# A change to a kernel

A Trainium2 kernel in raw Bass. Each change is traced through the code before it is run; then its result is given, and at the end why.

## The inputs

From the reference program:

~~~python
kernel_name = 'mk_gnn_resnorm_d4_gnn_r16_7f1e6d'
~~~

The reference program's inputs, by name, type and shape:

~~~text
x: float32 [3125, 256]
src: int32 [103125]
dst: int32 [103125]
edge_type_32: int32 [103125]
edge_weight: float32 [103125]
edge_weight1: float32 [103125, 1]
node_vec: float32 [3125]
L0_gnn_Wq: float32 [256, 256]
L0_gnn_bq: float32 [256]
L0_gnn_Wk: float32 [256, 256]
L0_gnn_bk: float32 [256]
L0_gnn_Wv: float32 [256, 256]
L0_gnn_bv: float32 [256]
L0_gnn_Wskip: float32 [256, 256]
L0_gnn_bskip: float32 [256]
L0_gnn_gamma: float32 [256]
L0_gnn_beta: float32 [256]
L1_gnn_bases: float32 [8, 256, 256]
L1_gnn_w_comp: float32 [32, 8]
L2_gnn_fc1_w: float32 [256, 256]
L2_gnn_attn_l1: float32 [8, 32]
L2_gnn_attn_r1: float32 [8, 32]
L2_gnn_bias1: float32 [256]
L2_gnn_fc2_w: float32 [256, 256]
L2_gnn_attn_l2: float32 [1, 256]
L2_gnn_attn_r2: float32 [1, 256]
L2_gnn_bias2: float32 [256]
L2_gnn_wb0: float32 [256, 256]
L2_gnn_bb0: float32 [256]
L2_gnn_wb1: float32 [256, 512]
L2_gnn_bb1: float32 [256]
L3_gnn_gat_w: float32 [256, 256]
L3_gnn_gat_a_src: float32 [4, 64]
L3_gnn_gat_a_tgt: float32 [4, 64]
L3_gnn_gat_b: float32 [256]
L3_gnn_ln_local_g: float32 [256]
L3_gnn_ln_local_b: float32 [256]
L3_gnn_ln_global_g: float32 [256]
L3_gnn_ln_global_b: float32 [256]
L3_gnn_ln2_g: float32 [256]
L3_gnn_ln2_b: float32 [256]
L3_gnn_in_proj_w: float32 [512, 256]
L3_gnn_conv_w: float32 [256, 4]
L3_gnn_conv_b: float32 [256]
L3_gnn_x_proj_w: float32 [48, 256]
L3_gnn_dt_proj_w: float32 [256, 16]
L3_gnn_dt_proj_b: float32 [256]
L3_gnn_A_log: float32 [256, 16]
L3_gnn_D_param: float32 [256]
L3_gnn_out_proj_w: float32 [256, 256]
L3_gnn_wl: float32 [256, 256]
L3_gnn_wg: float32 [256, 256]
L3_gnn_ff1_w: float32 [512, 256]
L3_gnn_ff1_b: float32 [512]
L3_gnn_ff2_w: float32 [256, 512]
L3_gnn_ff2_b: float32 [256]
~~~

## The kernel

This version passes the check below. Parts that the changes do not touch are left out, as marked.

~~~python
from contextlib import ExitStack
import concourse.bass as bass
from concourse import mybir
F32 = mybir.dt.float32
I32 = mybir.dt.int32
BF16 = mybir.dt.bfloat16
ALU = mybir.AluOpType
ACT = mybir.ActivationFunctionType
X = mybir.AxisListType.X
P = 128
N = 3125
E = 103125
F = 256
T = (N + P - 1) // P
# ... lines 15 to 22 left out
S = 8
# ... lines 24 to 29 left out
CHUNKS_MAX = 2 * ((E + E // P + (RUN - 1) * T) // RUN + T + 1)
FAR = 1.0e6
LOW = -1.0e30
# ... lines 33 to 37 left out
    def add(self, ins):
        ins.then_inc(self.sem, 1)
        self.n += 1
    def wait(self):
        self.eng.wait_ge(self.sem, self.base + self.n)
    def do(self, ins):
        self.add(ins)
        self.wait()
# ... lines 46 to 48 left out
def over_slots(ap, n):
    return ap.unsqueeze(1).to_broadcast([ap.shape[0], n, ap.shape[1]])
def over_dims(ap, n):
    return ap.unsqueeze(len(ap.shape)).to_broadcast(list(ap.shape) + [n])
# ... lines 53 to 59 left out
    return nc.Fori(first, end, engines=(eng.engine,), head_slot={eng.engine: 0})
# ... lines 61 to 65 left out
        def sb(name, shape, dt=F32):
            return ctx.enter_context(nc.sbuf_tensor(name, shape, dt))
        names = ["e_pads", "e_loaded", "e_iota", "e_steps", "e_casts", "e_hot0", "e_hot1", "e_summed0", "e_summed1",
                 "e_zeroed", "e_hist", "e_counts", "e_packed", "e_runs", "e_stored"]
        sems = {n[2:]: nc.alloc_semaphore(n) for n in names}
        hot, summed = [sems["hot0"], sems["hot1"]], [sems["summed0"], sems["summed1"]]
# ... lines 72 to 112 left out
            st = Steps(v, sems["steps"])
# ... lines 114 to 160 left out
            pe.wait_ge(sems["steps"], 1)
# ... lines 162 to 177 left out
        def sb(name, shape, dt=F32):
            return ctx.enter_context(nc.sbuf_tensor(name, shape, dt))
        names = ["n_pad", "n_degrees", "n_loaded", "n_iota", "n_steps", "n_starts", "n_stored", "n_reloaded", "n_keys",
                 "n_keys_stored", "n_info", "n_scattered", "n_limits", "n_signs", "n_placed"]
        sems = {n[2:]: nc.alloc_semaphore(n) for n in names}
# ... lines 183 to 237 left out
            st = Steps(v, sems["steps"])
# ... lines 239 to 310 left out
        def sb(name, shape, dt=F32):
            return ctx.enter_context(nc.sbuf_tensor(name, shape, dt))
        names = ["f_loaded", "f_steps", "f_zero", "f_pad", "f_iota"]
        sems = {n[2:]: nc.alloc_semaphore(n) for n in names}
        first = sb("f_first", [1, T], I32)
# ... lines 316 to 352 left out
            st = Steps(v, sems["steps"])
# ... lines 354 to 363 left out
            st.add(v.tensor_scalar(kp["ident"][:], f1[:], f2[:], None, ALU.is_equal))
# ... lines 365 to 378 left out
            st.do(v.tensor_copy(kp["sched"][:, COUNT, 0:T], per[:, 0, :]))
# ... lines 380 to 383 left out
                st.do(v.tensor_copy(kp["sched"][:, k, 1:T + 1], cum[:, k, :]))
            st.do(v.tensor_tensor(cum[:, RECORDS, :], cum[:, RECORDS, :], cum[:, USES, :], ALU.subtract))
            st.do(v.tensor_copy(kp["sched"][:, TAILS, 1:T + 1], cum[:, RECORDS, :]))
            st.do(v.scalar_tensor_tensor(kp["sched"][:, CODE, 1:T + 1], cum[:, USES, :], float(1 << TAIL_BITS),
                                         cum[:, RECORDS, :], ALU.mult, ALU.add))
            st.do(v.tensor_scalar(kp["sched"][:, WORD, 1:T + 1], kp["sched"][:, CODE, 1:T + 1], COUNT_BITS, None,
                                  ALU.logical_shift_left))
            st.add(v.tensor_tensor(kp["sched"][:, WORD, 1:T], kp["sched"][:, WORD, 1:T], kp["sched"][:, COUNT, 1:T],
                                   ALU.bitwise_or))
            st.do(v.tensor_scalar(more[:], per[:, 1, :], float(-AT_ONCE), 0.0, ALU.add, ALU.max))
            st.do(v.tensor_tensor_scan(cum_more[:], more[:], zero[:], 0.0, ALU.add, ALU.add))
            st.add(v.tensor_copy(kp["sched"][:, MORE, 1:T + 1], cum_more[:]))
            st.add(v.tensor_scalar(has_more[:], more[:], 1.0, 0.0, ALU.min, ALU.add, accum_out=long_tiles[:]))
            st.wait()
            st.add(v.tensor_copy(kp["sched"][:, MORE_AT, T:T + 1], long_tiles[:]))
            st.do(v.tensor_tensor(more[:], more[:], cum_more[:], ALU.subtract))
            st.do(v.scalar_tensor_tensor(more[:], more[:], float(AT_ONCE), per[:, 1, :], ALU.add, ALU.subtract))
            st.do(v.tensor_tensor(kp["sched"][:, MORE_AT, 0:T], more[:], all_records[:], ALU.add))
            st.do(v.tensor_scalar(kp["sched"][:, LATER, 0:T], per[:, 0, :], -2.0, None, ALU.add))
            st.do(v.tensor_tensor(cum[:, USES, :], cum[:, USES, :], tile_no[:], ALU.subtract))
            st.do(v.scalar_tensor_tensor(kp["sched"][:, LATER_CODE, 1:T + 1], cum[:, USES, :], float(1 << TAIL_BITS),
                                         cum[:, RECORDS, :], ALU.mult, ALU.add))
    finish(nc, list(sems.values()))
def build_slots(nc, io, dr, kp, pr):
    with ExitStack() as ctx:
        def sb(name, shape, dt=F32):
            return ctx.enter_context(nc.sbuf_tensor(name, shape, dt))
# ... lines 411 to 413 left out
        sems = {n[2:]: nc.alloc_semaphore(n) for n in names}
# ... lines 415 to 443 left out
            st = Steps(v, sems["steps"])
# ... lines 445 to 520 left out
        def _(pool):
            nc.gpsimd.iota(slot_i[:], [[1, W]], base=0, channel_multiplier=0).then_inc(sems["numbers"], 1)
            pool.wait_ge(sems["tables"], 2 + AT_ONCE)
            for t in range(T):
# ... lines 525 to 529 left out
                for k in range(AT_ONCE):
                    first = kp["info"][:, t, 1:2] if k == 0 else starts[k][:, t:t + 1]
# ... lines 532 to 578 left out
        def _(pe):
            pe.wait_ge(pr["loaded"], 16 * LOADS)
            def turn(t):
                j = t % 2
                for k, tile in enumerate((pr["x"][:, t, :], kp["x"][:, t, :])):
                    if t > 1:
                        pe.wait_ge(sems["xt"], 2 * (t - 2) + k + 1)
                    if k:
                        pe.wait_ge(x_in[t], 16)
                    transposed(pe, ps_t[k][j], tile, kp["ident"][:]).then_inc(sems["turned"], 1)
# ... lines 589 to 621 left out
def transposed(pe, ps, tile, ident, parts=2):
    for k in range(parts):
        ins = pe.transpose(ps[:, k, :], tile[:, k * P:(k + 1) * P], ident)
# ... lines 625 to 628 left out
        ins = pe.matmul(out, lhs_t[:, k, :], weight[:, k, :], start=start and k == 0,
                        stop=stop and bias is None and k == parts - 1)
    if bias is not None:
        ins = pe.matmul(out, ones, bias, start=False, stop=stop)
# ... lines 633 to 640 left out
def normal_apply(v, st, sems, small, out, src, n, gain=None, offset=None):
    v.wait_ge(sems["root"], n)
    st.do(v.reciprocal(small[:, 10:11], small[:, 9:10]))
    ins = v.tensor_scalar(out, src, small[:, 6:7], small[:, 10:11], ALU.subtract, ALU.mult)
# ... lines 645 to 647 left out
        ins = v.tensor_tensor(out, out, offset, ALU.add)
# ... lines 649 to 652 left out
def tile_of(buf, t):
    if isinstance(t, int):
        return buf[:, t, :]
    return buf[:, bass.ds(t, 1), :].rearrange("p a f -> p (a f)")
# ... lines 657 to 670 left out
CHUNKS, RECORDS, USES, COUNT, CODE, TAILS, LATER, LATER_CODE, MORE, MORE_AT, WORD = range(11)
# ... lines 672 to 674 left out
TAIL_BUF = 2
class Visit:
# ... lines 677 to 685 left out
        self.before, self.pairs = code >> TAIL_BITS, count >> 1
        self.tails, self.tail = code & ((1 << TAIL_BITS) - 1), count & 1
        self.records = self.before + self.tails
        self.chunks = self.before + self.records
        self.chunks_end = self.chunks + count
    def uses(self, j, b):
        return self.tails if b == TAIL_BUF else self.before + j
    def chunk(self, j, b):
        return self.chunks + j * 2 + (0 if b == TAIL_BUF else b)
FIRST_BUF, SECOND = 3, 4
class Stay:
    def __init__(self, eng, kp, t):
        def read(row, least, most):
            return eng.value_load(kp["sched"][0:1, row, bass.ds(t, 1)], min_val=least, max_val=most)
        code = read(LATER_CODE, 0, (CHUNKS_MAX // 2 << TAIL_BITS) + T)
        later = read(LATER, 0, E // S + 2)
        self.t, self.later = t, code >> TAIL_BITS
# ... lines 703 to 730 stand in the diff
        with eng.Fori(0, w.pairs) as j:
            chunk(w, j, 0)
            chunk(w, j, 1)
# ... lines 734 to 742 left out
def edge_layer(nc, io, dr, kp, layer):
    cfg = LAYERS[layer]
    H, width, values, table = cfg["heads"], cfg["width"], cfg["values"], dr[cfg["table"]]
    D = F // H
    nxt, handed = NEXT.get(layer), HANDED.get(layer)
    weights, biases = PRODUCTS[layer]
    with ExitStack() as ctx:
        def sb(name, shape, dt=F32):
            return ctx.enter_context(nc.sbuf_tensor(f"{layer}_{name}", shape, dt))
# ... lines 752 to 756 left out
        index_in, extras_in, gathered, released = (
            [sem(f"{n}{b}") for b in range(3)] for n in ("index_in", "extras_in", "gathered", "released"))
        begun, folded = sem("begun"), sem("folded")
        pace, steps, logits_ready, probs_ready = sem("pace"), sem("steps"), sem("logits_ready"), sem("probs_ready")
        loaded, rows_ready, written, xt_ready = sem("loaded"), sem("rows_ready"), sem("written"), sem("xt_ready")
        turned, made, pre_gelu, gelu_done = sem("turned"), sem("made"), sem("pre_gelu"), sem("gelu_done")
        new_x, ended, summed, added = sem("new_x"), sem("ended"), sem("summed"), sem("added")
        probs_in = sem("probs_in")
        sems = {"stats": sem("stats"), "variance": sem("variance"), "root": sem("root")}
        index = [sb(f"index{b}", [P, S], I32) for b in range(3)]
        extras = [sb(f"extras{b}", [P, S]) for b in range(3)]
        rows = [sb(f"rows{b}", [P, S, width]) for b in range(3)]
# ... lines 769 to 771 left out
        acc = sb("acc", [P, H, D + 1]) if pe_sums else sb("acc", [P, F])
        work = [sb(f"work{b}", [P, S, H, D + 1]) for b in range(3)] if pe_sums else [sb("work", [P, S, F])] * 3
        red = None if pe_sums else sb("red", [P, F])
        dots = sb("dots", [P, S, F]) if layer == "conv" else None
        ps_prob = ctx.enter_context(nc.psum_tensor(f"{layer}_psprob", [P, 512], F32))
        if layer == "conv":
            own = ctx.enter_context(nc.psum_tensor("conv_psown", [P, 512], F32))[:, 0:F]
        else:
            own = sb("own", [P, 8])
        logit, logit2 = sb("logit", [P, S + 1, h]), sb("logit2", [P, S, h])
        prob = ps_prob[:, 0:(S + 1) * h].rearrange("p (s h) -> p s h", h=h)
        top, new_top, den, part = (sb(n, [P, h]) for n in ("top", "newtop", "den", "part"))
# ... lines 784 to 794 left out
        banks = [ctx.enter_context(nc.psum_tensor(f"{layer}_ps{k}", [P, 512], F32)) for k in range(5 if nxt else 2)]
# ... lines 796 to 798 left out
        else:
            ps_sum = [bank[:, 0:H * (D + 1)] for bank in banks]
        loads = 16 * (len(VECTORS[layer]) + len(weights) + len(biases))
        block = ctx.enter_context(nc.Block())
        per_head = "p s (h d) -> p s h d"
        as_heads = "p (h d) -> p h d"
# ... lines 805 to 807 left out
        def _(sp):
# ... lines 809 to 815 left out
            def load_record(w, a, b):
                u = w.uses(a, b)
                pair = (w.records + a).with_bounds(min_val=0, max_val=CHUNKS_MAX // 2)
                record = dr["slots"][bass.ds(pair * 2 + (0 if b == TAIL_BUF else b), 1)].rearrange("k p (w s) -> p (k w) s", s=S)
                sp.wait_ge(gathered[b], 16 + u * 16 * S)
                sp.sem_inc(pace, 1)
                sp.dma_start(index[b][:], record[:, 0, :].bitcast(I32)).then_inc(index_in[b], 16)
                sp.wait_ge(released[b], u + 1)
                sp.dma_start(extras[b][:], record[:, 1, :]).then_inc(extras_in[b], 16)
# ... lines 825 to 828 left out
        def _(pool):
# ... lines 830 to 833 left out
            def gather(w, a, b):
                u = w.uses(a, b)
                pool.wait_ge(index_in[b], (u + 1) * 16)
                pool.sem_inc(pace, 1)
                pool.wait_ge(released[b], u + 1)
                pool.sem_inc(pace, 1)
                for s in range(S):
                    pool.indirect_dma_start(
                        out=rows[b][:, s, :], out_offset=None, in_=table,
                        in_offset=bass.IndirectOffsetOnAxis(ap=index[b][:, s:s + 1], axis=0),
                        bounds_check=limit, oob_is_err=False).then_inc(gathered[b], 16)
# ... lines 845 to 866 left out
        def _(v):
# ... lines 868 to 884 left out
            def logits(st, w, a, b):
                u = w.uses(a, b)
                v.wait_ge(gathered[b], 16 + (u + 1) * 16 * S)
                v.wait_ge(extras_in[b], (u + 1) * 16)
                lg = logit[:, 0:S, :]
                if layer == "conv":
                    st.do(v.tensor_tensor(dots[:], rows[b][:, :, 0:F], over_slots(own[:], S), ALU.mult))
                    v.wait_ge(probs_in, w.chunk(a, b) + 1)
                    st.do(v.tensor_reduce(lg, dots[:].rearrange(per_head, h=H), X, ALU.add))
                else:
                    st.do(v.tensor_tensor(logit2[:], rows[b][:, :, F:F + H], over_slots(own[:, 0:H], S), ALU.add))
                    st.do(v.scalar_tensor_tensor(lg, logit2[:], 0.2, logit2[:], ALU.mult, ALU.max))
                st.do(v.tensor_tensor(lg, lg, over_dims(extras[b][:], H), ALU.add))
                st.do(v.tensor_reduce(new_top[:], lg.rearrange("p s h -> p h s"), X, ALU.max))
                st.do(v.tensor_tensor(new_top[:], new_top[:], top[:], ALU.max))
                st.add(v.tensor_tensor(lg, lg, over_slots(new_top[:], S), ALU.subtract))
                v.tensor_tensor(logit[:, S, :], top[:], new_top[:], ALU.subtract).then_inc(logits_ready, 1)
            def weigh(st, w, a, b):
                c = w.chunk(a, b)
                first, second = (isinstance(a, int) and b == k for k in range(2))
# ... lines 905 to 1006 left out
                def chunk(w, a, b):
                    st = new_steps(v, steps)
                    logits(st, w, a, b)
                    weigh(st, w, a, b)
                    assert st.n == PER, (layer, 0, st.n)
                    v.sem_inc(ended, 1)
# ... lines 1013 to 1032 left out
            def exp(w, a, b):
                act.wait_ge(logits_ready, w.chunk(a, b) + 1)
                act.activation(prob[:], logit[:], ACT.Exp, scale=float(D) ** -0.5 if layer == "conv" else 1.0
                               ).then_inc(probs_ready, 1)
                if pe_sums:
                    act.activation(work[b][:, :, :, D], logit[:, 0:S, :], ACT.Exp, scale=float(D) ** -0.5
                                   ).then_inc(probs_in, 1)
# ... lines 1040 to 1079 left out
            def sum_slots(w, a, b):
                pe.wait_ge(released[b], w.uses(a, b) + 2)
                pe.wait_ge(probs_in, w.chunk(a, b) + 2)
                pe.wait_ge(added, w.chunk(a, b) + (2 if b == TAIL_BUF else 1))
                for s in range(S):
                    ins = pe.matmul(ps_sum[min(b, 1)], ident, work[b][:, s, :, :].rearrange("p h d -> p (h d)"),
                                    start=s == 0, stop=s == S - 1)
                ins.then_inc(summed, 1)
# ... lines 1088 to 1126 left out
        bank = at // BANK
# ... lines 1128 to 1136 left out
        def sb(name, shape, dt=F32):
            return ctx.enter_context(nc.sbuf_tensor("c_" + name, shape, dt))
        names = ["iota", "made_iota", "record_in", "turned", "taken", "steps", "hot0", "hot1", "summed0", "summed1",
                 "counted", "freed", "stored0", "stored1", "pace"]
        sems = {n: nc.alloc_semaphore("c_" + n) for n in names}
        stored = [sems[f"stored{k}"] for k in range(2)]
        hot, summed = [sems["hot0"], sems["hot1"]], [sems["summed0"], sems["summed1"]]
        record = sb("record", [G, D8, 2, S])
# ... lines 1145 to 1152 left out
        bank = [ctx.enter_context(nc.psum_tensor(f"c_ps{k}", [P, 512], F32)) for k in range(8)]
# ... lines 1154 to 1163 left out
            def load_record(r):
                rows = dr["slots"][bass.ds(r * 2, 2) if not isinstance(r, int) else slice(0, 2)]
                for k in range(2):
                    sp.dma_start(record[:, :, k, :], rows[k].rearrange("(g d) w -> g d w", d=D8)[:, :, 2 * S:3 * S]
                                 ).then_inc(sems["record_in"], 16)
# ... lines 1169 to 1178 left out
            st = Steps(v, sems["steps"])
# ... lines 1180 to 1187 left out
                st = new_steps(v, sems["steps"])
# ... lines 1189 to 1281 left out
        def sb(name, shape, dt=F32):
            return ctx.enter_context(nc.sbuf_tensor("d_" + name, shape, dt))
# ... lines 1284 to 1286 left out
        sems = {n: nc.alloc_semaphore("d_" + n) for n in names}
# ... lines 1288 to 1297 left out
        pairs = [sb(f"pairs{k}", [P, NP]) for k in range(2)]
        logit = [sb(f"logit{k}", [P, NP]) for k in range(2)]
        room = kp["b"][:].rearrange("p t f -> p (t f)")
        weight = [room[:, k * NP:(k + 1) * NP] for k in range(2)]
        flipped = sb("flipped", [P, NP])
        top, lift = ([sb(f"{n}{k}", [P, 1]) for k in range(2)] for n in ("top", "lift"))
        minus_half = sb("minushalf", [P, 1])
        part, tmp = sb("part", [P, 1]), sb("tmp", [P, F])
# ... lines 1306 to 1310 left out
        bank = [ctx.enter_context(nc.psum_tensor(f"d_ps{k}", [P, 512], F32)) for k in range(7)]
# ... lines 1312 to 1365 left out
            st = Steps(v, sems["steps"])
# ... lines 1367 to 1373 left out
                v.tensor_scalar(diag[h % 2][:], kp["ident"][:], el[:, h:h + 1], None, ALU.mult
                                ).then_inc(sems["diag"], 1)
# ... lines 1376 to 1434 left out
            def weigh(t, half):
                at = slice(0, FIRST_EXP) if half == 0 else slice(FIRST_EXP, NP)
                act.wait_ge(sems["topped"], t + 1)
                if t > 1:
                    act.wait_ge(sems["flipped"], GROUPS * (t - 1))
                act.activation(weight[t % 2][:, at], logit[t % 2][:, at], ACT.Exp, bias=lift[t % 2][:]
                               ).then_inc(weights[half], 1)
# ... lines 1442 to 1528 left out
def layer_norm(v, st, sems, small, out, src, gain=None, offset=None):
# ... lines 1530 to 1532 left out
def relation_layer(nc, io, dr, kp):
    J, C = P // S, 2 * S
    HN, wide = 8, F + 16
    with ExitStack() as ctx:
        def sb(name, shape, dt=F32):
            return ctx.enter_context(nc.sbuf_tensor("rel_" + name, shape, dt))
# ... lines 1539 to 1543 left out
        indexed, gathered, spread, released = (
            [sem(f"{n}{b}") for b in range(3)] for n in ("indexed", "gathered", "spread", "released"))
# ... lines 1546 to 1549 left out
        taken, summed, steps, folded = sem("taken"), sem("summed"), sem("steps"), sem("folded")
        new_x, turned, xt_ready, made = sem("new_x"), sem("turned"), sem("xt_ready"), sem("made")
        rows_ready, written, pace, pace_pe = sem("rows_ready"), sem("written"), sem("pace"), sem("pace_pe")
        sems = {"stats": sem("stats"), "variance": sem("variance"), "root": sem("root")}
        bases = sb("bases", [P, BASES, 2, F])
        comp = sb("comp", [P, 4 * BASES])
        record, words = sb("record", [C, J, 3 * S]), sb("words", [C, 3, P])
# ... lines 1557 to 1559 left out
        rows = [sb(f"rows{b}", [P, S, F]) for b in range(3)]
        factor = [sb(f"factor{b}", [P, S * BASES, J]) for b in range(3)]
        sums = sb("sums", [P, 2, BASES, P])
# ... lines 1563 to 1593 left out
            def load_record(r):
                sp.dma_start(record[:], dr["slots"][bass.ds(r * 2, 2) if not isinstance(r, int) else slice(0, 2)
                                                    ].rearrange("k (g d) w -> (k g) d w", d=J)[:, :, 2 * S:5 * S]
                             ).then_inc(record_in, 16)
# ... lines 1598 to 1614 left out
            def gather(w, a, b):
                pool.wait_ge(indexed[b], w.records + a + 1)
                pool.sem_inc(pace, 1)
                pool.wait_ge(released[b], w.uses(a, b) + 1)
                pool.sem_inc(pace, 1)
                for g in range(S):
                    pool.indirect_dma_start(
                        out=rows[b][:, g, :], out_offset=None, in_=dr["x1"],
                        in_offset=bass.IndirectOffsetOnAxis(ap=index[b][:, g:g + 1], axis=0),
                        bounds_check=limit, oob_is_err=False).then_inc(gathered[b], 16)
# ... lines 1625 to 1671 left out
            def weigh(r):
                v.wait_ge(weights_made, r + 1)
                v.tensor_tensor(weight.rearrange("p (c b) -> p c b", b=BASES),
                                ps_made.rearrange("p (c b) -> p c b", b=BASES), over_dims(norm[:], BASES), ALU.mult
                                ).then_inc(weighed, 1)
# ... lines 1677 to 1819 left out
        def _(pe):
            ident = kp["ident"][:]
# ... lines 1822 to 1845 left out
            def add_chunk(w, a, b, t=None):
# ... lines 1847 to 1850 left out
                pe.wait_ge(gathered[b], 16 + (u + 1) * (16 * S))
# ... lines 1852 to 1857 left out
                ins.then_inc(released[b], 1)
            def apply_bases(t, h):
# ... lines 1860 to 1865 left out
                if h == 1:
                    ins.then_inc(summed, 1)
            def finish_tile(t):
                pe.wait_ge(new_x, t + 1)
                transposed(pe, ps_t, cur, ident).then_inc(turned, 1)
                pe.wait_ge(xt_ready, t + 1)
                product(pe, ps_end[:, 0:wide], xt, fc1).then_inc(made, 1)
            def pair(w, a, t=None, before=None):
# ... lines 1874 to 1881 left out
                pe.wait_ge(spread[1], w.uses(a, 1) + 1)
# ... lines 1883 to 1886 left out
            def tail(w):
# ... lines 1888 to 1912 left out
def attend_and_scan(nc, io, dr, kp):
    H, D, NS, R = 4, F // 4, 16, 16
    width = F + H
    with ExitStack() as ctx:
        def sb(name, shape, dt=F32):
            return ctx.enter_context(nc.sbuf_tensor("m_" + name, shape, dt))
# ... lines 1919 to 1923 left out
        index_in, extras_in, gathered, released = (
            [sem(f"{n}{b}") for b in range(5)] for n in ("index_in", "extras_in", "gathered", "released"))
        pace, begun, g_steps = sem("pace"), sem("begun"), sem("g_steps")
        logits_ready, probs_ready, summed, added = sem("logits_ready"), sem("probs_ready"), sem("summed"), sem("added")
        names = ["loaded", "steps", "rows", "turned", "xt", "xz", "conv", "xc", "zz", "dbc", "dbc_out", "spread_w",
                 "spread", "dt", "soft_steps", "soft_out", "dt_ready", "made_one", "decay", "states", "sums", "y", "made",
                 "yout", "stored", "alog"]
# ... lines 1931 to 1945 stand in the diff
        a = sb("a", [P, 2, NS])
        xs, xst = sb("xs", [P, F]), sb("xst", [P, 2, P])
        seq = sb("seq", [P, 2, P + 3])
        cv, one = sb("cv", [P, 2, P]), sb("one", [P, 1])
        xc, zz = sb("xc", [P, 2, 2 * P]), sb("zz", [P, 2, 2 * P])
        dbc = sb("dbc", [R + 2 * NS, P])
# ... lines 1952 to 1958 stand in the diff
        state = ctx.enter_context(nc.psum_tensor("m_psstate", [P, NS, P], F32))
        ps_t = bank[0][:, 0:F].rearrange("p (k c) -> p k c", k=2)
        ps_xz = bank[0][:].rearrange("p (k c) -> p k c", k=4)
        ps_d = bank[1][0:R + 2 * NS, 0:P]
# ... lines 1963 to 1971 stand in the diff
        def per_channel(vec):
            return vec.rearrange("(k p) -> p k", p=P)
        def parity(buf, t):
            return buf[:, t % 2, :] if isinstance(t, int) else \
# ... lines 1976 to 1984 left out
        def _(sp):
# ... lines 1986 to 1992 left out
            def load_record(w, j, b):
                n = w.uses(j, b)
                at = w.record(j, b)
                at = at.with_bounds(min_val=0, max_val=CHUNKS_MAX + 1)
                record = dr["slots"][bass.ds(at, 1)].rearrange(
                    "k p (w s) -> p (k w) s", s=S)
                sp.wait_ge(gathered[b], 16 + n * 16 * S)
# ... lines 2000 to 2011 stand in the diff
                prime(pool, dr, spares[b], gathered[b])
            limit = pool.to_reg(NP - 1)
            def gather(w, j, b):
                n = w.uses(j, b)
                pool.wait_ge(index_in[b], (n + 1) * 16)
                pool.sem_inc(pace, 1)
                pool.wait_ge(released[b], n + 1)
                pool.sem_inc(pace, 1)
                for s in range(S):
                    pool.indirect_dma_start(
# ... lines 2022 to 2032 stand in the diff
            def project(t):
                pe.wait_ge(sems["rows"], t * 16 + 16)
                if not (isinstance(t, int) and t == 0):
                    pe.wait_ge(sems["zz"], t)
                transposed(pe, ps_t, xs, kp["ident"][:]).then_inc(sems["turned"], 1)
# ... lines 2038 to 2043 left out
            def front(t):
# ... lines 2045 to 2050 left out
                ins.then_inc(sems["dbc"], 1)
                pe.wait_ge(sems["dbc_out"], t + 1)
# ... lines 2053 to 2087 stand in the diff
            front(0)
            project(1)
            tiles(pe, tile)
        @block.scalar
        def _(act):
# ... lines 2093 to 2095 left out
            act.activation(a[:], a[:], ACT.Exp).then_inc(sems["alog"], 1)
            act.wait_ge(sems["made_one"], 1)
            def load_rows(t):
                if not (isinstance(t, int) and t == 0):
                    act.wait_ge(sems["turned"], t)
                act.dma_start(xs[:], rows_at(dr["scan_x"], t)).then_inc(sems["rows"], 16)
            def write_bc(t):
# ... lines 2103 to 2105 left out
                act.dma_start(dr["bc"], dbc[R:R + 2 * NS, :]).then_inc(sems["spread_w"], 16)
            def spread_bc(t):
                act.wait_ge(sems["spread_w"], t * 16 + 16)
                if not (isinstance(t, int) and t == 0):
                    act.wait_ge(sems["states"], t * 2)
                act.dma_start(bc[:], on_all(dr["bc"].rearrange("a c -> (a c)"))).then_inc(sems["spread"], 16)
            def turn(t):
                act.wait_ge(sems["turned"], t + 1)
                act.activation(xst[:], ps_t, ACT.Copy).then_inc(sems["xt"], 1)
# ... lines 2115 to 2132 left out
            def soft(t):
# ... lines 2134 to 2139 left out
                for k in range(2):
                    half = slice(k * P, (k + 1) * P)
                    act.activation(u[:, half], ps_dt[:, k, :], ACT.Identity, bias=db[:, k:k + 1]
                                   ).then_inc(sems["soft_out"], 1)
                act.wait_ge(sems["soft_steps"], 2)
                act.activation(e[:], mag[:], ACT.Exp, scale=-1.0).then_inc(sems["soft_steps"], 1)
                act.wait_ge(sems["soft_steps"], 3)
# ... lines 2147 to 2155 stand in the diff
                act.activation(yr[:], ps_o, ACT.Copy).then_inc(sems["yout"], 1)
                act.wait_ge(sems["yout"], t + 2)
                act.dma_start(rows_at(dr["scan_y"], t), yr[:]).then_inc(sems["stored"], 16)
            def tile(t, has_front, ahead):
# ... lines 2160 to 2177 stand in the diff
            load_rows(0)
            turn(0)
# ... lines 2180 to 2185 left out
            turn(1)
            gates(1)
            tiles(act, tile)
            act.wait_ge(sems["stored"], 16 * T + 16)
# ... lines 2190 to 2196 stand in the diff
            v.memset(one[:], 1.0).then_inc(sems["made_one"], 1)
            st = Steps(v, sems["steps"])
# ... lines 2199 to 2203 left out
            st.wait()
            def front_conv(st, t):
# ... lines 2206 to 2208 left out
                for i in range(4):
# ... lines 2210 to 2217 left out
                    st.wait()
                v.sem_inc(sems["conv"], 1)
            def front_soft_out(st, t):
                v.wait_ge(sems["soft_out"], t * 3 + 3)
                st.do(v.scalar_tensor_tensor(d1[:], w1[:], 1.0, e[:], ALU.subtract, ALU.subtract))
                st.do(v.tensor_tensor(d1[:], ln[:], d1[:], ALU.subtract))
                if not (isinstance(t, int) and t == 0):
                    v.wait_ge(sems["decay"], t * 2)
                st.do(v.scalar_tensor_tensor(dt[:], u[:], 0.0, d1[:], ALU.max, ALU.add))
                v.wait_ge(sems["xc"], t + 1)
                st.do(v.tensor_tensor(dtx[:], dt[:], parity(xc, t), ALU.mult))
# ... lines 2229 to 2236 stand in the diff
                st.do(v.tensor_tensor(carry[:, k, :], da[:, k, :, 0], last[:, k, :], ALU.mult))
                st.add(v.tensor_tensor(state[:, :, 0], state[:, :, 0], carry[:, k, :], ALU.add))
                st.add(v.memset(da[:, k, :, 0], 0.0))
                st.wait()
                states = state[:].rearrange("p n c -> p (n c)")
                st.do(v.tensor_tensor_scan(states, da[:, k, :, :].rearrange("p n c -> p (n c)"), states, 0.0,
                                           ALU.mult, ALU.add))
# ... lines 2244 to 2250 stand in the diff
                for k in range(2):
                    st.add(v.scalar_tensor_tensor(y[:, k, :], parity(xc, t)[:, k * P:(k + 1) * P], dp[:, k:k + 1],
                                                  ps_y[:, k, :], ALU.mult, ALU.add))
                st.wait()
# ... lines 2255 to 2331 stand in the diff
            front_soft_out(st, 0)
            front_conv(st, 1)
            assert st.n == START, ("scan", "START", st.n)
            tile(0, True, True, None)
            with tile_loop(nc, v, 1, T - 2) as t:
# ... lines 2337 to 2346 stand in the diff
    B = 5
    assert T % B == 0 and (B * P) % 2 == 0
    W = B * P // 2
    with ExitStack() as ctx:
        def sb(name, shape, dt=F32):
            return ctx.enter_context(nc.sbuf_tensor("j_" + name, shape, dt))
# ... lines 2353 to 2383 left out
        def _(pool):
            for t in range(T):
                pool.indirect_dma_start(out=kp["b"][:, t, :], out_offset=None, in_=dr["scan_y"],
                                        in_offset=bass.IndirectOffsetOnAxis(ap=kp["info"][:, t, 3:4], axis=0),
                                        bounds_check=NP - 1, oob_is_err=False).then_inc(sems["gathered"], 16)
# ... lines 2389 to 2398 left out
        def _(pe):
            ident, ones = kp["ident"][:], kp["ones"][:, :]
            pe.wait_ge(sems["loaded"], 16 * LOADS)
            pe.wait_ge(sems["gmax_in"], 1)
            pe.transpose(region[0][0:1, 0, 0:P], gm[:], ident).then_inc(sems["gmax_turned"], 1)
            pe.wait_ge(sems["gmax_row"], 1)
            pe.matmul(region[1][:, 0, 0:1], ones, grow[:], start=True, stop=True).then_inc(sems["gmax_spread"], 1)
            def turn(dst, src):
                for j in range(B):
                    for k in range(2):
                        ins = pe.transpose(dst[:, j, k * P:(k + 1) * P], src[:, j, k * P:(k + 1) * P], ident)
                ins.then_inc(sems["turned"], 1)
            def turn_local(i):
                pe.wait_ge(sems["turn"], i * 3 + 1)
                turn(region[0], hl)
            def gate(i, taken):
                pe.wait_ge(sems["turn"], i * 3 + 2)
# ... lines 2416 to 2577 left out
def network(nc, io, result):
# ... lines 2579 to 2596 left out
    with ExitStack() as ctx:
        def sb(name, shape, dt=F32):
            return ctx.enter_context(nc.sbuf_tensor("k_" + name, shape, dt))
# ... lines 2600 to 2607 left out
        with ExitStack() as projections:
            def held(name, shape):
                return projections.enter_context(nc.sbuf_tensor("p_" + name, shape, F32))
# ... lines 2611 to 2653 left out
~~~

## The check

Each version is built for the chip and then run in the instruction-level simulator with its race detector on. The run must end, and the outputs must be finite and agree with the reference within bounds. A version can fail by a data race, a semaphore race, a deadlock, NaN or inf, wrong values, a read of memory that it has not written, or a refusal by the build. The simulator fills memory that was never written with NaN and refuses most reads of bytes that still belong to an earlier tile. The race detector takes semaphore waits and drains, with what follows from them, as order. Queue order serves between TensorE's matmuls and transposes, except in the row-tile case below; on another engine it does not order a compute instruction's write after an earlier compute instruction's read, whatever the distance. It also counts as data races, when nothing orders them, two engines on one PSUM bank and 32-partition quadrant, reads included; two matmuls from different row tiles of one tiling mode into one bank and quadrant; and two Pool instructions in which different Q7 cores both read or both write the same 16 partitions, the cores being counted from each operand's start partition. A wait on an engine's compute instruction covers its earlier compute instructions. Most reads of SBUF or PSUM bytes last written under another tensor's name are refused, padding included.

## Change 1, to the kernel above

~~~diff
--- before.py
+++ after.py
@@ -703,28 +703,24 @@
         self.tails = code & ((1 << TAIL_BITS) - 1)
         self.pairs, self.tail = later >> 1, later & 1
         self.records = self.later + self.tails + t
-        self.chunks = self.later + self.records + t
+        self.steps = self.records
     def uses(self, j, b):
         if b >= FIRST_BUF:
             return self.t
         return self.tails if b == TAIL_BUF else self.later + j
-    def chunk(self, j, b):
-        if b >= FIRST_BUF:
-            return self.chunks + (b - FIRST_BUF)
-        return self.chunks + j * 2 + (2 if b == TAIL_BUF else 2 + b)
+    def step(self, j, b):
+        return self.steps if b == FIRST_BUF else self.steps + 1 + j
     def record(self, j, b):
         if b >= FIRST_BUF:
             return self.records * 2 + (b - FIRST_BUF)
         return (self.records + j) * 2 + (2 if b == TAIL_BUF else 2 + b)
-def bank_of(b):
-    return (0, 1, 1, 0, 1)[b]
 def stay(eng, w, chunk):
     with eng.If(w.pairs > 0):
         with eng.Fori(0, w.pairs) as j:
-            chunk(w, j, 0)
-            chunk(w, j, 1)
+            chunk(w, j, (0, 1))
     with eng.If(w.tail > 0):
-        chunk(w, w.pairs, TAIL_BUF)
+        chunk(w, w.pairs, (TAIL_BUF,))
+FIRST_TWO = (FIRST_BUF, SECOND)
 def visit(eng, kp, t, chunk, in_first=None):
     w = Visit(eng, kp, t)
     if in_first is None:
@@ -1931,15 +1927,17 @@
         sems = {n: sem(n) for n in names}
         spare_room = kp["b"][:].rearrange("p t f -> p (t f)")
         index = [sb(f"index{b}", [P, S], I32) for b in range(5)]
-        extras = [sb(f"extras{b}", [P, S]) for b in range(5)]
+        masks = {bufs: sb(f"masks{bufs[0]}", [P, len(bufs) * S]) for bufs in ((0, 1), (TAIL_BUF,), FIRST_TWO)}
+        extras = {b: room[:, i * S:(i + 1) * S] for bufs, room in masks.items() for i, b in enumerate(bufs)}
         rows = [sb(f"rows{b}", [P, S, width]) for b in range(5)]
-        work = [sb(f"work{b}", [P, S, F])[:] for b in range(2)]
+        work = [sb(f"work{b}", [P, S, F])[:] for b in range(3)]
         work.append(spare_room[:, 2 * NS * P:2 * NS * P + S * F].rearrange("p (s f) -> p s f", s=S))
-        work += work[0:2]
+        work = {FIRST_BUF: work[0], SECOND: work[1], 0: work[2], 1: work[3], TAIL_BUF: work[0]}
         spares = [sb(f"spare{b}", [1, 4], I32) for b in range(5)]
         acc, own = sb("acc", [P, F]), sb("own", [P, 8])
-        logit, logit2 = sb("logit", [P, S + 1, H]), sb("logit2", [P, S, H])
-        top, new_top, den, part = (sb(n, [P, H]) for n in ("top", "newtop", "den", "part"))
+        logit, logit2 = sb("logit", [P, 1 + 2 * S, H]), sb("logit2", [P, 2 * S, H])
+        top = logit[:, 0, :]
+        new_top, den, part = (sb(n, [P, H]) for n in ("newtop", "den", "part"))
         w_in, w_out, w_x = sb("win", [P, 2, 2 * F]), sb("wout", [P, 2, F]), sb("wx", [P, 2, R + 2 * NS])
         w_dt = sb("wdt", [R, F])
         cw, cb, db, dp = sb("cw", [P, 2, 4]), sb("cb", [P, 2]), sb("db", [P, 2]), sb("dp", [P, 2])
@@ -1952,7 +1950,7 @@
         bc = sb("bc", [P, 2 * NS * P])
         u, dt, e, w1, d1, ln, mag = (sb(n, [P, 2 * P]) for n in ("u", "dt", "e", "w1", "d1", "ln", "mag"))
         da = spare_room[:, 0:2 * NS * P].rearrange("p (k n c) -> p k n c", k=2, n=NS)
-        hs = sb("hs", [P, 2, NS, P])
+        hs = sb("hs", [P, NS, P])
         last, carry = sb("last", [P, 2, NS]), sb("carry", [P, 2, NS])
         y, yr = sb("y", [P, 2, P]), sb("yr", [P, F])
         bank = [ctx.enter_context(nc.psum_tensor(f"m_ps{k}", [P, 512], F32)) for k in range(4)]
@@ -1963,9 +1961,9 @@
         ps_dt = bank[1][:, 0:F].rearrange("p (k c) -> p k c", k=2)
         ps_o = bank[1][:, 0:F]
         ps_y = bank[1][:, F:2 * F].rearrange("p (k c) -> p k c", k=2)
-        prob = bank[2][:, 0:(S + 1) * H].rearrange("p (s h) -> p s h", h=H)
+        prob = bank[2][:, 0:(1 + 2 * S) * H].rearrange("p (s h) -> p s h", h=H)
         dtx = bank[2][:, P:P + F]
-        ps_sum = [bank[3][:, 0:F], bank[3][:, F:2 * F]]
+        ps_sum = bank[3][:, 0:F]
         block = ctx.enter_context(nc.Block())
         LOADS = 9
         per_head, as_heads = "p s (h d) -> p s h d", "p (h d) -> p h d"
@@ -2000,12 +1998,14 @@
                 sp.sem_inc(pace, 1)
                 sp.dma_start(index[b][:], record[:, 0, :].bitcast(I32)).then_inc(index_in[b], 16)
                 sp.wait_ge(released[b], n + 1)
-                sp.dma_start(extras[b][:], record[:, 1, :]).then_inc(extras_in[b], 16)
+                sp.dma_start(extras[b], record[:, 1, :]).then_inc(extras_in[b], 16)
+            def load_records(w, j, bufs):
+                for b in bufs:
+                    load_record(w, j, b)
             with tile_loop(nc, sp, 0, T) as t:
                 w = Stay(sp, kp, t)
-                load_record(w, 0, FIRST_BUF)
-                load_record(w, 0, SECOND)
-                stay(sp, w, load_record)
+                load_records(w, 0, FIRST_TWO)
+                stay(sp, w, load_records)
         @block.gpsimd
         def _(pool):
             for b in range(5):
@@ -2022,11 +2022,13 @@
                         out=rows[b][:, s, :], out_offset=None, in_=dr["gat3"],
                         in_offset=bass.IndirectOffsetOnAxis(ap=index[b][:, s:s + 1], axis=0),
                         bounds_check=limit, oob_is_err=False).then_inc(gathered[b], 16)
+            def gathers(w, j, bufs):
+                for b in bufs:
+                    gather(w, j, b)
             with tile_loop(nc, pool, 0, T) as t:
                 w = Stay(pool, kp, t)
-                gather(w, 0, FIRST_BUF)
-                gather(w, 0, SECOND)
-                stay(pool, w, gather)
+                gathers(w, 0, FIRST_TWO)
+                stay(pool, w, gathers)
         @block.tensor
         def _(pe):
             pe.wait_ge(sems["loaded"], 16 * LOADS)
@@ -2053,35 +2055,36 @@
                 for k in range(2):
                     ins = pe.matmul(ps_dt[:, k, :], w_dt[:, k * P:(k + 1) * P], dbc[0:R, :], start=True, stop=True)
                 ins.then_inc(sems["dt"], 1)
-            def sum_states(t, has_front):
-                if has_front:
-                    pe.wait_ge(sems["soft_out"], t * 3 + 5)
-                for k in range(2):
-                    pe.wait_ge(sems["states"], t * 2 + k + 1)
-                    for n in range(NS):
-                        ins = pe.matmul(ps_y[:, k, :], kp["ident"][:], hs[:, k, n, :], start=n == 0, stop=n == NS - 1)
-                    ins.then_inc(sems["sums"], 1)
+            def sum_states(t, k):
+                pe.wait_ge(sems["states"], t * 2 + k + 1)
+                for n in range(NS):
+                    ins = pe.matmul(ps_y[:, k, :], kp["ident"][:], hs[:, n, :], start=n == 0, stop=n == NS - 1)
+                ins.then_inc(sems["sums"], 1)
             def flow_out(t):
                 pe.wait_ge(sems["y"], t + 2)
                 pe.wait_ge(sems["yout"], t + 1)
                 for k in range(2):
                     ins = pe.matmul(ps_o, y[:, k, :], w_out[:, k, :], start=k == 0, stop=k == 1)
                 ins.then_inc(sems["made"], 1)
-            def sum_slots(w, j, b):
-                pe.wait_ge(released[b], w.uses(j, b) + 2)
-                pe.wait_ge(added, w.chunk(j, b) + 2)
-                for s in range(S):
-                    ins = pe.matmul(ps_sum[bank_of(b)], kp["ident"][:], work[b][:, s, :], start=s == 0, stop=s == S - 1)
+            def sum_slots(w, j, bufs):
+                pe.wait_ge(added, w.step(j, bufs[0]) + 2)
+                for b in bufs:
+                    pe.wait_ge(released[b], w.uses(j, b) + 2)
+                    for s in range(S):
+                        ins = pe.matmul(ps_sum, kp["ident"][:], work[b][:, s, :], start=b == bufs[0] and s == 0,
+                                        stop=b == bufs[-1] and s == S - 1)
                 ins.then_inc(summed, 1)
             def tile(t, has_front, ahead):
                 w = Stay(pe, kp, t)
                 if has_front:
                     front(t + 1)
-                sum_slots(w, 0, FIRST_BUF)
-                sum_states(t, has_front)
+                sum_slots(w, 0, FIRST_TWO)
+                if has_front:
+                    pe.wait_ge(sems["soft_out"], t * 3 + 5)
+                sum_states(t, 0)
                 if ahead:
                     project(t + 2)
-                sum_slots(w, 0, SECOND)
+                sum_states(t, 1)
                 flow_out(t)
                 stay(pe, w, sum_slots)
             project(0)
@@ -2147,9 +2150,10 @@
                 act.activation(w1[:], e[:], ACT.Identity, bias=one[:]).then_inc(sems["soft_steps"], 1)
                 act.wait_ge(sems["soft_steps"], 4)
                 act.activation(ln[:], w1[:], ACT.Ln).then_inc(sems["soft_out"], 1)
-            def exp(w, j, b):
-                act.wait_ge(logits_ready, w.chunk(j, b) + 1)
-                act.activation(prob[:], logit[:], ACT.Exp).then_inc(probs_ready, 1)
+            def exp(w, j, bufs):
+                n = 1 + S * len(bufs)
+                act.wait_ge(logits_ready, w.step(j, bufs[0]) + 1)
+                act.activation(prob[:, 0:n, :], logit[:, 0:n, :], ACT.Exp).then_inc(probs_ready, 1)
             def store(t):
                 act.wait_ge(sems["made"], t + 1)
                 act.wait_ge(sems["stored"], t * 16 + 16)
@@ -2160,18 +2164,18 @@
                 w = Stay(act, kp, t)
                 if ahead:
                     load_rows(t + 2)
-                exp(w, 0, FIRST_BUF)
+                exp(w, 0, FIRST_TWO)
                 if has_front:
                     keep_dbc(t + 1)
                     write_bc(t + 1)
                 decay(t)
                 if has_front:
                     soft(t + 1)
-                exp(w, 0, SECOND)
+                if ahead:
+                    turn(t + 2)
                 if has_front:
                     spread_bc(t + 1)
                 if ahead:
-                    turn(t + 2)
                     gates(t + 2)
                 store(t)
                 stay(act, w, exp)
@@ -2190,7 +2194,6 @@
         @block.vector
         def _(v):
             START, PER, CONV = 27, 30, 10
-            G_PER, G_PRO, G_END = 11, 3, 2
             for b in (FIRST_BUF, SECOND, 0, 1, TAIL_BUF):
                 v.memset(rows[b][:], 0.0).then_inc(released[b], 1)
             v.sem_inc(added, 2)
@@ -2229,8 +2232,6 @@
                 v.sem_inc(sems["dt_ready"], 1)
             def scan(st, t, k):
                 v.wait_ge(sems["spread"], t * 16 + 16)
-                if not (isinstance(t, int) and t == 0):
-                    v.wait_ge(sems["sums"], t * 2)
                 b_rows = bc[:, 0:NS * P].rearrange("p (n c) -> p n c", n=NS)
                 st.do(v.tensor_tensor(state[:], over_slots(dtx[:, k * P:(k + 1) * P], NS), b_rows, ALU.mult))
                 v.wait_ge(sems["decay"], t * 2 + k + 1)
@@ -2244,7 +2245,9 @@
                 st.add(v.tensor_copy(last[:, k, :], state[:, :, P - 1]))
             def outflow(st, t, k):
                 c_rows = bc[:, NS * P:2 * NS * P].rearrange("p (n c) -> p n c", n=NS)
-                st.do(v.tensor_tensor(hs[:, k, :, :], state[:], c_rows, ALU.mult))
+                if k or not (isinstance(t, int) and t == 0):
+                    v.wait_ge(sems["sums"], t * 2 + k)
+                st.do(v.tensor_tensor(hs[:], state[:], c_rows, ALU.mult))
                 v.sem_inc(sems["states"], 1)
             def finish_y(st, t):
                 v.wait_ge(sems["sums"], t * 2 + 2)
@@ -2255,77 +2258,77 @@
                 v.wait_ge(sems["zz"], t + 1)
                 v.tensor_tensor(y[:].rearrange("p k c -> p (k c)"), y[:].rearrange("p k c -> p (k c)"), parity(zz, t),
                                 ALU.mult).then_inc(sems["y"], 1)
-            def logits(st, w, j, b):
-                n = w.uses(j, b)
-                v.wait_ge(gathered[b], 16 + (n + 1) * 16 * S)
-                v.wait_ge(extras_in[b], (n + 1) * 16)
-                lg = logit[:, 0:S, :]
-                st.do(v.tensor_tensor(logit2[:], rows[b][:, :, F:F + H], over_slots(own[:, 0:H], S), ALU.add))
-                st.do(v.scalar_tensor_tensor(lg, logit2[:], 0.2, logit2[:], ALU.mult, ALU.max))
-                st.do(v.tensor_tensor(lg, lg, over_dims(extras[b][:], H), ALU.add))
-                st.do(v.tensor_reduce(new_top[:], lg.rearrange("p s h -> p h s"), X, ALU.max))
-                st.do(v.tensor_tensor(new_top[:], new_top[:], top[:], ALU.max))
-                st.add(v.tensor_tensor(lg, lg, over_slots(new_top[:], S), ALU.subtract))
-                v.tensor_tensor(logit[:, S, :], top[:], new_top[:], ALU.subtract).then_inc(logits_ready, 1)
-            def weigh(st, w, j, b, before=None):
-                n, c = w.uses(j, b), w.chunk(j, b)
-                first, second = b == FIRST_BUF, b == SECOND
+            def logits(st, w, j, bufs):
+                n = S * len(bufs)
+                lg = logit[:, 1:1 + n, :]
+                for i, b in enumerate(bufs):
+                    v.wait_ge(gathered[b], 16 + (w.uses(j, b) + 1) * 16 * S)
+                    v.wait_ge(extras_in[b], (w.uses(j, b) + 1) * 16)
+                    st.add(v.tensor_tensor(logit2[:, i * S:(i + 1) * S, :], rows[b][:, :, F:F + H],
+                                           over_slots(own[:, 0:H], S), ALU.add))
+                st.wait()
+                st.do(v.scalar_tensor_tensor(lg, logit2[:, 0:n, :], 0.2, logit2[:, 0:n, :], ALU.mult, ALU.max))
+                st.do(v.tensor_tensor(lg, lg, over_dims(masks[bufs][:], H), ALU.add))
+                st.do(v.tensor_reduce(new_top[:], logit[:, 0:1 + n, :].rearrange("p s h -> p h s"), X, ALU.max))
+                v.tensor_tensor(logit[:, 0:1 + n, :], logit[:, 0:1 + n, :], over_slots(new_top[:], 1 + n), ALU.subtract
+                                ).then_inc(logits_ready, 1)
+            def weigh(st, w, j, bufs):
+                c, n = w.step(j, bufs[0]), S * len(bufs)
                 v.wait_ge(probs_ready, c + 1)
-                v.tensor_tensor(work[b].rearrange(per_head, h=H), rows[b][:, :, 0:F].rearrange(per_head, h=H),
-                                over_dims(prob[:, 0:S, :], D), ALU.mult).then_inc(released[b], 1)
-                st.add(v.tensor_copy(top[:], new_top[:]))
-                st.add(v.tensor_tensor(den[:], den[:], prob[:, S, :], ALU.mult))
-                st.add(v.tensor_reduce(part[:], prob[:, 0:S, :].rearrange("p s h -> p h s"), X, ALU.add))
-                acc_h = acc[:].rearrange(as_heads, h=H)
-                if before is not None:
-                    v.wait_ge(summed, c)
-                    v.tensor_tensor(tile_of(kp["a"], before), acc[:], ps_sum[1], ALU.add).then_inc(added, 1)
-                elif not first:
-                    v.wait_ge(summed, c)
-                    v.wait_ge(added, c + 1)
-                    if second:
-                        v.tensor_copy(acc[:], ps_sum[0]).then_inc(added, 1)
-                    else:
-                        v.tensor_tensor(acc[:], acc[:], ps_sum[0 if b == 1 else 1], ALU.add).then_inc(added, 1)
-                    v.wait_ge(added, c + 2)
-                    st.add(v.tensor_tensor(acc_h, acc_h, over_dims(prob[:, S, :], D), ALU.mult))
+                for i, b in enumerate(bufs):
+                    v.tensor_tensor(work[b].rearrange(per_head, h=H), rows[b][:, :, 0:F].rearrange(per_head, h=H),
+                                    over_dims(prob[:, 1 + i * S:1 + (i + 1) * S, :], D), ALU.mult
+                                    ).then_inc(released[b], 1)
+                st.add(v.tensor_copy(top, new_top[:]))
+                st.add(v.tensor_tensor(den[:], den[:], prob[:, 0, :], ALU.mult))
+                st.add(v.tensor_reduce(part[:], prob[:, 1:1 + n, :].rearrange("p s h -> p h s"), X, ALU.add))
                 st.wait()
                 st.do(v.tensor_tensor(den[:], den[:], part[:], ALU.add))
+            def hand_over(w, before):
+                v.wait_ge(summed, w.steps)
+                v.tensor_tensor(tile_of(kp["a"], before), acc[:], ps_sum, ALU.add).then_inc(added, 1)
+            def add_up(st, w, j, bufs):
+                c = w.step(j, bufs[0])
+                acc_h = acc[:].rearrange(as_heads, h=H)
+                v.wait_ge(summed, c)
+                v.tensor_tensor(acc[:], acc[:], ps_sum, ALU.add).then_inc(added, 1)
+                v.wait_ge(added, c + 2)
+                st.do(v.tensor_tensor(acc_h, acc_h, over_dims(prob[:, 0, :], D), ALU.mult))
             def tile(t, front, ahead, before):
                 w = Stay(v, kp, t)
                 g = new_steps(v, g_steps)
                 g.add(v.memset(den[:], 0.0))
-                g.add(v.memset(top[:], LOW))
+                g.add(v.memset(top, LOW))
                 g.add(v.tensor_copy(own[:, 0:H], kp["er"][:, bass.ds(t, 1), 0:H].rearrange("p a h -> p (a h)")))
                 g.wait()
                 v.sem_inc(begun, 1)
-                assert g.n == G_PRO
-                logits(g, w, 0, FIRST_BUF)
-                weigh(g, w, 0, FIRST_BUF, before)
+                logits(g, w, 0, FIRST_TWO)
+                weigh(g, w, 0, FIRST_TWO)
+                if before is not None:
+                    hand_over(w, before)
+                    v.wait_ge(added, w.steps + 2)
+                g.do(v.memset(acc[:], 0.0))
                 st = new_steps(v, sems["steps"])
                 scan(st, t, 0)
                 outflow(st, t, 0)
                 scan(st, t, 1)
                 outflow(st, t, 1)
-                logits(g, w, 0, SECOND)
-                weigh(g, w, 0, SECOND)
-                assert g.n == G_PRO + 2 * G_PER - 1, g.n
                 if front:
                     front_soft_out(st, t + 1)
                 if ahead:
                     front_conv(st, t + 2)
                 finish_y(st, t)
                 assert not front or st.n == PER - (0 if ahead else CONV), ("scan", "PER", st.n)
-                def chunk(w, j, b):
+                def chunk(w, j, bufs):
                     g = new_steps(v, g_steps)
-                    logits(g, w, j, b)
-                    weigh(g, w, j, b)
-                    assert g.n == G_PER, g.n
+                    logits(g, w, j, bufs)
+                    weigh(g, w, j, bufs)
+                    add_up(g, w, j, bufs)
                     v.sem_inc(begun, 1)
                 stay(v, w, chunk)
                 g = new_steps(v, g_steps)
                 g.add(v.tensor_copy(tile_of(kp["den"], t), den[:]))
-                g.add(v.tensor_copy(tile_of(kp["top"], t), top[:]))
+                g.add(v.tensor_copy(tile_of(kp["top"], t), top))
                 g.wait()
                 v.sem_inc(begun, 1)
             front_conv(st, 0)
@@ -2337,10 +2340,11 @@
                 tile(t, True, True, t - 1)
             tile(T - 2, True, False, T - 3)
             tile(T - 1, False, False, T - 2)
-            chunks = v.value_load(kp["sched"][0:1, CHUNKS, T:T + 1], min_val=1, max_val=CHUNKS_MAX)
-            v.wait_ge(summed, chunks)
-            v.tensor_tensor(tile_of(kp["a"], T - 1), acc[:], ps_sum[1], ALU.add).then_inc(added, 1)
-            v.wait_ge(added, chunks + 2)
+            w = Stay(v, kp, T - 1)
+            steps = w.steps + 1 + w.pairs + w.tail
+            v.wait_ge(summed, steps)
+            v.tensor_tensor(tile_of(kp["a"], T - 1), acc[:], ps_sum, ALU.add).then_inc(added, 1)
+            v.wait_ge(added, steps + 2)
             v.sem_inc(begun, 1)
     finish(nc, all_sems)
 def join(nc, io, dr, kp, result):
~~~

### Trace

1. The hunks in order.
- `Stay`: `chunks`, `chunk` and `bank_of` go; `steps = records` and `step(j, b)` arrive. `stay` hands buffer tuples `(0, 1)`, `(TAIL_BUF,)`; `FIRST_TWO = (3, 4)`.
- Buffers: `masks` (three tiles) with `extras` as slices; three `work` tiles plus spare room, mapped by a dict; `logit` of 17 slots with `top` as slot 0; `logit2` of 16.
- `hs` loses its k dimension. `prob` becomes 68 columns of bank 2; `ps_sum` is one half of bank 3.
- sp and pool loop over tuples.
- PE: `sum_states(t, k)`, `sum_slots` over a tuple, `project(t + 2)` between the two `sum_states` calls.
- ACT: `exp` over `1 + S*len(bufs)` slots; `turn(t + 2)` moves before `spread_bc`.
- Vector: the `sums` wait moves from `scan` to `outflow`; `logits`, `weigh`, `hand_over`, `add_up`, `tile` and the epilogue are rewritten.

2. Step numbers. Is `records` the number of earlier steps? `later + tails + t` counts earlier pairs, tails and one first step per tile, so yes. The tail gets j = `w.pairs`, giving steps+1+pairs. The epilogue's `w.steps + 1 + w.pairs + w.tail` is the total. Closed.

3. `added` and `summed`. `added` starts at 2. Step 0: PE waits 2, `summed` becomes 1. Step 1: vector waits `summed` 1, adds, `added` = 3; PE waits 3. Step c: the vector waits `summed` c, reads bank 3, raises `added` to c+2, and PE writes after c+2. `hand_over` does the same at `w.steps`. No increment is missing, and bank 3 is never touched by both engines at once.

4. Arithmetic of `acc`. After the hand-over it is cleared by `g.do(v.memset(acc[:], 0.0))`, behind `v.wait_ge(added, w.steps + 2)`. Each later step adds the previous sum and scales by `prob[:, 0, :]`, the exp of top minus new_top. The last sum is added at hand-over. This matches the old recurrence.

5. `top` as slot 0. The subtract overwrites it in place, incrementing `logits_ready`. ACT reads it, and `st.add(v.tensor_copy(top, new_top[:]))` follows the wait on `probs_ready`. The next reduce over `0:1 + n` follows `st.wait()`. `prob` ends at column 68 and `dtx` begins at 128. Both share bank 2, but ACT writes `prob` only between `logits_ready` and `probs_ready`, while the vector engine waits. Closed.

6. `masks`. Keys `(0, 1)`, `(2,)`, `(3, 4)` match every tuple passed, and width 8 or 16 equals n. SP reloads `extras[b]` after `released[b]`, which is incremented by a multiply behind the mask read. Closed.

7. `hs` in one half. `outflow(t, 1)` waits `sums` 2t+1, meaning that the half-0 matmuls are done; `outflow(t, 0)` waits 2t. Tile 0, k=0 has no earlier reader. Closed.

8. Could the new order deadlock? Vector `outflow(t, 1)` needs PE `sum_states(t, 0)`, which needs `soft_out` 3t+5 from ACT `soft(t + 1)`. That stands after `exp` and `decay(t)`, both fed already. PE then runs `project(t + 2)`, needing rows loaded at the ACT tile's start, then presumably `xt` from `turn(t + 2)`, now before `spread_bc`. `spread_bc(t + 1)` waits `states` 2t+2, which the vector engine reaches. The inner lines of `project` and `gates` are left out; the printed lines show no cycle.

9. Space. `work` adds 8192 bytes per partition and `hs` gives back 8192; `logit` and `logit2` add 128 each and `top` gives back 16. The spare room needs 4096 + 2048 = 6144 elements of 6400. Growth is small.

10. `work` reuse. The map is `{FIRST_BUF: work[0], SECOND: work[1], 0: work[2], 1: work[3], TAIL_BUF: work[0]}`. PE reads the rooms in step c and increments `summed` to c+1. The vector engine writes in `weigh`, before `add_up`. What has it waited for at step c's multiply? The previous `add_up` was step c-1 and waited `v.wait_ge(summed, c - 1)`, so steps up to c-2 are finished. Step c-1 may still be in PE, so consecutive steps must use different rooms, or have another wait between them.

11. First to pair: w0,w1 then w2,w3, which differ. First to tail with no pairs: w0 again, but `finish_y` waits `sums` 2t+2, and those matmuls follow `sum_slots(w, 0, FIRST_TWO)` on PE, whose matmuls complete in program order by the Trainium skill's TensorE page. Closed.

12. Pair j to pair j+1: both write w2 and w3. Take steps = 0, j = 0 and 1, so c = 1 and 2. At c = 2 the multiply follows `gathered`, `extras_in` and `probs_ready`. `gathered` comes from pool, which waits `index_in` and `released`; `extras_in` from SP, which waits `gathered` and `released`; `probs_ready` from ACT, which waits `logits_ready`. `released` comes from the vector engine alone. None passes through PE. The last `summed` wait was 1, while PE's reads of w2,w3 for step 1 give 2. The write is unordered after those reads.

13. Tail to the next tile's first: the tail at step c reads w0. The next `weigh(g, w, 0, FIRST_TWO)` writes w0 before `hand_over` waits `summed`. ACT's `exp` precedes `keep_dbc`, so no wait on PE's later work comes first; `store(t)` waits `made`, issued before PE's `stay`. This too is open. `tile_loop` names only its own engine, and no barrier appears.

14. Do such tiles occur? E over N is 33 edges per node, with S = 8 per record, so at least one tile's largest degree gives five or more records. After the first two of such a tile, three or more remain: a pair plus a tail, or two pairs. The index data is not printed, but an odd remainder or four records somewhere among 25 tiles is nearly sure. The old code alternated rooms between consecutive chunks; the merged steps no longer do.

15. The forecast is a data race on `work`: a vector write while PE's reads of the previous step are unordered. It needs only one tile with two pairs or a tail, and the detector reports it whatever the timing. Counts, values, banks and queue order otherwise close.

Verdict before the run: it fails with a data race (chance of passing: 9 in 100).

### Result

The version failed with a data race.

~~~text
RaceCondition: Single-core race (core 0)
WRITE(m_work2) without proper synchronization with prior op READ(m_work2) which is PE instruction #9312, but this WRITE is only synchronized with PE instructions through #9311.
Prior Instruction I-17401 :  PE Matmult wait:S[m_released0]>=R[PE_tmp_17398] out=[dt.float32@m_ps3_set:[[512, 128], [1, 256]]] in=[dt.float32@m_work2_set:[[2048, 128], [1, 256]], dt.float32@k_ident_set:[[128, 128], [1, 128]]] start_tensor_calc=True stop_tensor_calc=False tile_size=(128, 128) tile_position=(0, 0) 
Current Instruction I-18420 : DVE TensorTensor wait:S[m_probs_ready]>=R[DVE_tmp_18417] out=[dt.float32@m_work2_set:[[2048, 128], [1, 2048]]] in=[dt.float32@m_rows0_set:[[2080, 128], [260, 8], [1, 256]], dt.float32@m_ps2_set+4:[[512, 128], [1, 32], [0, 64]]] op=AluOpType.mult  update:S[m_released0]++1
~~~

## Trying a fix

Step 12 found it: `m_work2` is the room of buffer 0, PE #9312 reads it in the preceding pair, and the next multiply (I-18420) is ordered only through #9311. Each multiply needs `summed` c first; step 13's tail-to-first case needs `hand_over` before `weigh`.

~~~diff
--- before.py
+++ after.py
@@ -2275,4 +2275,6 @@
             def weigh(st, w, j, bufs):
                 c, n = w.step(j, bufs[0]), S * len(bufs)
+                if bufs != FIRST_TWO:
+                    v.wait_ge(summed, c)
                 v.wait_ge(probs_ready, c + 1)
                 for i, b in enumerate(bufs):
@@ -2304,8 +2306,8 @@
                 v.sem_inc(begun, 1)
                 logits(g, w, 0, FIRST_TWO)
-                weigh(g, w, 0, FIRST_TWO)
                 if before is not None:
                     hand_over(w, before)
                     v.wait_ge(added, w.steps + 2)
+                weigh(g, w, 0, FIRST_TWO)
                 g.do(v.memset(acc[:], 0.0))
                 st = new_steps(v, sems["steps"])
~~~

At step c the multiply now follows `summed` c, so every PE read of the rooms up to step c-1 is complete, across tiles too. PE's step c-1 needs only `released` and `added` counts that the vector engine has already given, so no cycle arises. Step totals and space are unchanged, and tile 0 gains no wait. A second fault in the reordered scan, resting on left-out lines, could still show. Chance of passing: 84 in 100.

The patched version passed the check.

The patch cures the fault; it was not run on a chip. The multiply gives up its overlap with PE's preceding sums, and `add_up` repeats the wait. "Each multiply needs `summed` c first" is too wide: a tile's first pair, or a tail after pairs, needs only c-1. "tile 0 gains no wait" holds for its first step alone. "needs only" omits `flow_out`'s waits, queued earlier. No run tested the `hand_over` move alone.

## Why change 1 failed

A multiply may overwrite a room only after PE has finished the step that last read it. The change merged chunks and gave all pair steps the same rooms, while `add_up` kept its wait behind the multiply. The passing kernel also wrote before its `summed` wait, but a room came back two chunks later at the earliest, which the previous chunk's wait covered. By the Trainium skill's architecture page, engines run in parallel and unsynchronised access to the same memory is a real hazard, so a chip is exposed too.

The trace in hindsight. Step 12 decided it; steps 10 and 14 supplied the wait count and the loss of alternation. The result settles that some tile has at least two pairs, which step 14 only estimated. Step 13's tail-to-first race on w0 was not reported and not run on its own; by the code it is real after any tile before T-1 that has a tail, and the patched version removes it because `hand_over` now precedes `weigh`. Step 15 says "It needs only one tile with two pairs or a tail": a tail in tile T-1 alone is not enough, since no later first step writes w0. Step 8 rested on left-out lines of `project`, `gates` and `decay`; the patched version's run ended without a deadlock.

To carry over. When chunks are merged into larger steps and buffers are remapped, check for each room whether the waits made before the write, directly or through another engine, cover the step that last read that room, not just the step before that one.
